# A change to a kernel

A Trainium2 kernel in raw Bass. Each change is traced through the code before it is run; then its result is given, and at the end why.

## The inputs

The reference program's inputs, by name, type and shape:

~~~text
L0_attn_x: float32 [16, 256, 128]
L0_attn_Wq: float32 [128, 128]
L0_attn_bq: float32 [128]
L0_attn_Wk: float32 [128, 128]
L0_attn_bk: float32 [128]
L0_attn_Wv: float32 [128, 128]
L0_attn_bv: float32 [128]
L0_attn_Wo: float32 [128, 128]
L0_attn_bo: float32 [128]
L0_ffn_gate_w: float32 [32, 128]
L0_ffn_gate_bias: float32 [32]
L0_ffn_expert_gate: float32 [32, 64, 128]
L0_ffn_expert_up: float32 [32, 64, 128]
L0_ffn_expert_down: float32 [32, 128, 64]
L0_ffn_shared_gate: float32 [128, 128]
L0_ffn_shared_up: float32 [128, 128]
L0_ffn_shared_down: float32 [128, 128]
~~~

## The kernel

This version passes the check below. Parts that the changes do not touch are left out, as marked.

~~~python
import concourse.bass as bass
from concourse import mybir
from contextlib import ExitStack
TOKENS, DIM = 4096, 128
SEQ, HEADS, HEAD_DIM = 256, 16, 8
EXPERTS, INTER = 32, 64
EXPERT_GROUPS, TOP_K, TOP_GROUPS = 4, 8, 2
ROUTED_SCALING = 2.5
LN_EPS = 1e-5
GROUP = 512
GROUPS = TOKENS // GROUP
TILES = GROUP // 128
SEQS = GROUP // SEQ
CHUNK = 64
CHUNKS = SEQ // CHUNK
QUADS = HEADS // 4
BLOCKS = EXPERTS * INTER // 128 + 1
ROUTED = BLOCKS - 1
# ... lines 19 to 29 stand in the diff
                         up_d, down_d, const_d, out_d):
    F32, F32R = mybir.dt.float32, mybir.dt.float32r
    ALU = mybir.AluOpType
    ACT = mybir.ActivationFunctionType
    AX = mybir.AxisListType
    ctx = ExitStack()
    with ctx:
        def sb(name, shape, dt=F32):
            return ctx.enter_context(nc.sbuf_tensor(name, shape, dt))
        def sem(name):
            return ctx.enter_context(nc.semaphore(name))
# ... lines 41 to 45 left out
        ident, block_mask, tri = views["ident"], views["block"], views["tri"]
        head_ones, lower, in_quad = views["ones"], views["lower"], views["head"]
        attn_w = sb("attn_w", [128, 4 * DIM + EXPERTS])
        wqT, wkT, wvT, woT = (attn_w[:, i * DIM:(i + 1) * DIM] for i in range(4))
# ... lines 50 to 60 left out
        neg_half = sb("neg_half", [128, TILES])
        NC = SEQS * CHUNKS
        xT = sb("xT", [128, NC, 2, CHUNK])
        xT_once = xT[:, :, 0, :]
        qT, kT = sb("qT", [128, GROUP]), sb("kT", [128, GROUP])
        k_sum = sb("k_sum", [128, GROUP])
# ... lines 67 to 70 left out
        probs = sb("probs", [128, SEQS, QUADS, CHUNKS, 2, CHUNK])
        inv_den = sb("inv_den", [128, TILES * HEADS])
        inv_wide = sb("inv_wide", [128, TILES * HEADS, HEAD_DIM])
        inv_denT = sb("inv_denT", [128, GROUP])
        attnT = sb("attnT", [128, GROUP])
        x_tok = sb("x_tok", [128, TILES, DIM])
        resid = sb("resid", [128, TILES, DIM])
# ... lines 78 to 84 stand in the diff
        x1_lo = [sb(f"x1_lo{u}", [128, GROUP], F32R) for u in range(2)]
        NE = TILES * EXPERTS
        NG = TILES * EXPERT_GROUPS
        exp_neg = sb("exp_neg", [128, NE])
# ... lines 89 to 94 left out
        masked = sb("masked", [128, NE])
        top_vals = sb("top_vals", [128, TILES, 8])
        replaced = sb("replaced", [128, NE])
        weight_sum = sb("weight_sum", [128, TILES])
# ... lines 99 to 107 stand in the diff
        var2, rstd2 = sb("var2", [128, TILES]), sb("rstd2", [128, TILES])
        neg_mean2, shift2 = sb("neg_mean2", [128, TILES]), sb("shift2", [128, TILES])
        out_sb = sb("out_sb", [128, TILES, DIM])
        raw = weight_wide[:, :, :].rearrange("p b t -> p (b t)")
        gate_raw, up_raw, down_raw = (raw[:, i * BLOCKS * 128:(i + 1) * BLOCKS * 128] for i in range(3))
        weight_d = nc.dram_tensor("weight_d", (2, EXPERTS, GROUP), F32).ap()
        banks = [ctx.enter_context(nc.psum_tensor(f"bank{i}", [128, 512], F32)) for i in range(8)]
        up_banks = banks[0:3]
        y_bank = banks[3]
        mid_banks = banks[4:6]
        work_bank = banks[6]
        o_bank = banks[7]
        seq_banks = (o_bank, work_bank)
        apart, const_loaded, zeroed, w_attn_loaded = (sem(n) for n in ("apart", "const_loaded", "zeroed", "w_attn_loaded"))
        gate_loaded, up_loaded, down_loaded, gate_split, up_split, down_split, setup_chain = (
            sem(n) for n in ("gate_loaded", "up_loaded", "down_loaded", "gate_split", "up_split", "down_split", "setup_chain"))
        bias_mm, bias_done, xT_loaded, q_proj = (sem(n) for n in ("bias_mm", "bias_done", "xT_loaded", "q_proj"))
        q_exp, k_proj, k_exp, q_masked = (sem(n) for n in ("q_exp", "k_proj", "k_exp", "q_masked"))
        v_proj, v_copied, kT_turned = (sem(n) for n in ("v_proj", "v_copied", "kT_turned"))
        kT_copied, kv_ready, kv_copied, k_scanned = (sem(n) for n in ("kT_copied", "kv_ready", "kv_copied", "k_scanned"))
        qk_sum_done, scores_ready, probs_done, o_ready = (sem(n) for n in ("qk_sum_done", "scores_ready", "probs_done", "o_ready"))
        den_ready, inv_done, inv_widened, inv_turned = (sem(n) for n in ("den_ready", "inv_done", "inv_widened", "inv_turned"))
# ... lines 130 to 136 stand in the diff
        gated_done, down_done, y_copied = (sem(n) for n in ("gated_done", "down_done", "y_copied"))
        vector_weighted, pool_weighted = (sem(n) for n in ("vector_weighted", "pool_weighted"))
        hidden_hi_done, vector_lo_done, pool_lo_done = (sem(n) for n in ("hidden_hi_done", "vector_lo_done", "pool_lo_done"))
# ... lines 140 to 145 stand in the diff
            return reached(len(blocks) * g + sum(i <= n for i in blocks))
        def schedule(slot, eng):
            def run(slots, g, u, **what):
                for n in slots:
                    slot(n, g, u, **what)
            every, head, rest = range(SLOTS), range(HEAD_SLOTS), range(HEAD_SLOTS, SLOTS)
            run(every, -2, 0, ffn=False, mid=False, front=True, tail=False)
# ... lines 153 to 166 left out
        def _(sp):
# ... lines 168 to 178 left out
            sp.dma_start(gate_raw, up_d[:, 0:BLOCKS * 128]).then_inc(gate_loaded, 16)
            sp.dma_start(up_raw, up_d[:, BLOCKS * 128:2 * BLOCKS * 128]).then_inc(up_loaded, 16)
            sp.dma_start(down_raw, down_d).then_inc(down_loaded, 16)
            def slot(n, g, u, ffn, mid, front, tail):
                m = g + 1
                if mid and n == 0:
                    at = address(m * GROUP)
                    sp.wait_ge(x_bias_done, reached(m))
                    sp.sem_inc(apart, 1)
                    sp.dma_start(x_tok[:, :, :], x_d[bass.ds(at, GROUP), :].rearrange("(a p) c -> p a c", p=128)
                                 ).then_inc(x_tok_loaded, 16)
                    sp.wait_ge(v_proj, reached(SEQS * (m + 1)))
                    sp.sem_inc(apart, 1)
# ... lines 192 to 198 stand in the diff
                    sp.sem_inc(apart, 1)
                    sp.dma_start(out_d[bass.ds(at, GROUP), :].rearrange("(a p) c -> p a c", p=128),
                                 out_sb[:, :, :]).then_inc(out_stored, 16)
                if mid and n == 14:
                    for p in range(PIECES):
                        sp.wait_ge(wide_loaded[p], reached(32 * m))
                        sp.sem_inc(apart, 1)
                    sp.wait_ge(weightT_copied, reached(m + 1))
                    sp.sem_inc(apart, 1)
                    sp.dma_start(weight_d[1 - u], weightT[:, :]).then_inc(weight_written, 16)
                    for p in range(PIECES - 1):
                        load_wide(p, m, 1 - u)
            def load_wide(p, g, u):
                sp.wait_ge(weight_written, reached(16 * (g + 1)))
                sp.sem_inc(apart, 1)
# ... lines 214 to 228 left out
        def _(pe):
            def mm(out, lhsT, rhs, start=True, stop=True, **k):
                return nc.tensor.matmul(out, lhsT, rhs, start=start, stop=stop, **k)
# ... lines 232 to 234 left out
            def up(n, g, u):
# ... lines 236 to 241 left out
                cols = slice(128 * n, 128 * n + 128)
                for k, hi, lo, ready in ((2 * n, gate_hi, gate_lo, g_ready), (2 * n + 1, up_hi, up_lo, u_ready)):
                    before = k - 3
                    if before < 0:
                        before = {0: 2 * BLOCKS - 1, 1: 2 * BLOCKS - 3, 2: 2 * BLOCKS - 2}[k]
                        base = BLOCKS * (g - 1)
                    else:
                        base = BLOCKS * g
                    if before % 2:
                        pe.wait_ge(gated_done, reached(base + before // 2 + 1))
                    else:
                        pe.wait_ge(silu_done, reached(base + before // 2 + 1))
# ... lines 254 to 256 left out
                    mm(out, lo[:, cols], x1_hi[u][:, :], start=False).then_inc(ready, 1)
            def down(n, g):
                if n in POOL_LOWS:
                    pe.wait_ge(pool_lo_done, through(POOL_LOWS, n, g))
                else:
                    pe.wait_ge(vector_lo_done, through(VECTOR_LOWS, n, g))
                if isinstance(g, int) and g == 0 and n == 0:
# ... lines 264 to 270 stand in the diff
                   ).then_inc(down_done, 1)
            def scores(m, pair):
                b, q = divmod(2 * pair, QUADS)
                if pair == 0:
# ... lines 275 to 281 stand in the diff
                    t = slice(b * SEQ + c * CHUNK, b * SEQ + (c + 1) * CHUNK)
                    for half in range(2):
                        for i in range(2):
                            rows = slice(32 * (q + i), 32 * (q + i) + 32)
                            last = mm(mid_banks[i][64 * half:64 * half + 64, 128 * c:128 * c + 128],
                                      kT[rows, t], q_heads[rows, half:4:2, t])
                            if c == CHUNKS - 1 and half == 1:
                                last.then_inc(scores_ready, 1)
            def between_chunks(m, b):
                if b == 0:
                    pe.wait_ge(k_exp, reached(m + 1))
                    pe.wait_ge(q_exp, reached(m + 1))
                    pe.wait_ge(kv_copied, reached(SEQS * (m + 1)))
# ... lines 295 to 298 left out
            def within_chunks(m, b):
                pe.wait_ge(probs_done, reached(SEQS * QUADS * m + QUADS * (b + 1)))
                for c in range(CHUNKS):
                    t = slice(b * SEQ + c * CHUNK, b * SEQ + (c + 1) * CHUNK)
                    for pair in range(2):
                        for q in range(QUADS):
                            v = v_pair[:, (b * CHUNKS + c) * QUADS + q, 2 * pair:2 * pair + 2, :]
                            last = mm(o_bank[32 * q:32 * q + 32, t], v, probs[:, b, q, c, pair, :],
                                      start=False, stop=pair == 1, skip_group_check=True)
                if b == SEQS - 1:
                    last.then_inc(o_ready, 1)
            def slot(n, g, u, ffn, mid, front, tail):
                m, f = g + 1, g + 2
                if tail and n == 0:
# ... lines 313 to 327 stand in the diff
                    for i in range(TILES):
# ... lines 329 to 360 stand in the diff
                    for i in range(TILES):
                        last = mm(mid_banks[0][:, EXPERTS * i:EXPERTS * (i + 1)],
# ... lines 363 to 370 stand in the diff
                        if b == 0:
                            pe.wait_ge(k_exp, reached(f + 1))
                        else:
                            pe.wait_ge(q_exp, reached(f + 1))
                        for c in range(CHUNKS):
# ... lines 376 to 417 stand in the diff
        @block.scalar
        def _(act):
            act.wait_ge(w_attn_loaded, 32)
            def high_part(n, g):
                if n in POOL_WEIGHTED:
# ... lines 423 to 440 stand in the diff
                    last = nc.scalar.activation(dst[:, i, :], rows[:, i, :], ACT.Identity,
                                                scale=rstd[:, i:i + 1], bias=shift[:, i:i + 1])
# ... lines 443 to 472 stand in the diff
                        if b == 0:
                            act.wait_ge(zeroed, 1)
                            act.wait_ge(kv_ready, reached(SEQS * f))
                        first = b * CHUNKS * QUADS
                        for half in range(2):
                            rows, dims = slice(64 * half, 64 * half + 64), slice(HEAD_DIM * half, HEAD_DIM * (half + 1))
                            last = nc.scalar.activation(
                                v_pair[rows, first:first + CHUNKS * QUADS, 0:4:3, dims],
                                seq_banks[b][rows, :].rearrange("p (a j d) -> p a j d", j=2, d=16)[:, :, :, dims], ACT.Copy)
                        last.then_inc(v_copied, 1)
                if front and n == 11:
                    for b in range(SEQS):
                        act.wait_ge(kT_turned, reached(SEQS * f + b + 1))
# ... lines 486 to 509 stand in the diff
                    nc.scalar.activation(exp_neg[:, :], mid_banks[0][:, 0:NE], ACT.Exp, scale=-1.0
                                         ).then_inc(gate_exp, 1)
                if front and n == 8:
                    act.wait_ge(k_proj, reached(f + 1))
                    act.wait_ge(o_ready, reached(f))
                    act.wait_ge(kT_turned, reached(SEQS * f))
                    act.wait_ge(k_scanned, reached(SEQS * f))
                    nc.scalar.activation(kT[:, :], o_bank[:, :], ACT.Exp, bias=attn_cols[:, 1:2]
                                         ).then_inc(k_exp, 1)
# ... lines 519 to 530 left out
                if isinstance(g, int) and g == -2 and n == 14:
                    act.wait_ge(gate_loaded, 16)
                    nc.scalar.activation(gate_hi[:, :], gate_raw, ACT.Copy).then_inc(gate_split, 1)
                if isinstance(g, int) and g == -2 and n == 16:
                    act.wait_ge(up_loaded, 16)
                    nc.scalar.activation(up_hi[:, :], up_raw, ACT.Copy).then_inc(up_split, 1)
                if isinstance(g, int) and g == -1 and n == 1:
                    act.wait_ge(down_loaded, 16)
                    nc.scalar.activation(down_hi[:, :], down_raw, ACT.Copy).then_inc(down_split, 1)
            schedule(slot, act)
        @block.vector
        def _(dve):
            V = nc.vector
            dve.wait_ge(w_attn_loaded, 32)
            V.tensor_copy(bv_wide[:, :], attn_cols[:, 2:3].to_broadcast([128, 128])).then_inc(setup_chain, 1)
            V.memset(neg_half[:, :], -0.5).then_inc(setup_chain, 1)
            dve.sem_inc(resid2_done, 1)
            dve.wait_ge(const_loaded, 48)
            dve.wait_ge(bias_mm, 1)
            V.tensor_tensor(row_bias[:, :], mid_banks[0][:, 0:DIM], row_bias[:, :], ALU.add
# ... lines 551 to 558 stand in the diff
                if n in VECTOR_WEIGHTED:
                    for p in range((n - 1) // PIECE + 1):
                        dve.wait_ge(wide_loaded[p], reached(32 * (g + 1)))
                        dve.sem_inc(apart, 1)
                    V.tensor_tensor(u_bank[:, :], u_bank[:, :], weight_wide[:, n - 1, :], ALU.mult
# ... lines 564 to 570 stand in the diff
                    b, q = divmod(i, QUADS)
                    dve.wait_ge(scores_ready, reached(SEQS * QUADS * m + i + 1))
                    if i == 0:
                        dve.wait_ge(o_ready, reached(m))
                    V.tensor_tensor(probs[:, b, q, :, :, :].rearrange("p c j s -> p (c j) s"),
                                    mid_banks[i % 2][:, :].rearrange("p (c s) -> p c s", s=CHUNK),
# ... lines 577 to 583 stand in the diff
                dve.wait_ge(chain, reached(base + 1))
                dve.sem_inc(apart, 1)
                for i in range(TILES):
# ... lines 587 to 594 stand in the diff
            def by_group(a):
                return a[:, :].rearrange("p (k e) -> p k e", k=NG)
            def linked(ins, m, number):
                ins.then_inc(route_chain, 1)
                dve.wait_ge(route_chain, reached(ROUTE_LINKS * m + number))
                dve.sem_inc(apart, 1)
            def expert_scores(m):
                dve.wait_ge(gate_exp, reached(m + 1))
# ... lines 603 to 628 left out
            def expert_weights(m):
# ... lines 630 to 636 left out
                dve.wait_ge(weight_turned, reached(m))
                linked(V.scalar_tensor_tensor(weight[:, :], replaced[:, :], -2.0e38, score[:, :], ALU.is_lt, ALU.mult), m, 12)
                linked(V.tensor_reduce(weight_sum[:, :], by_tile(weight), AX.X, ALU.add), m, 13)
                linked(V.tensor_scalar(weight_sum[:, :], weight_sum[:, :], 1e-20, 1.0 / ROUTED_SCALING,
                                       ALU.add, ALU.mult), m, 14)
                linked(V.reciprocal(weight_sum[:, :], weight_sum[:, :]), m, 15)
                V.tensor_tensor(by_tile(weight), by_tile(weight),
                                weight_sum[:, :].unsqueeze(2).to_broadcast([128, TILES, EXPERTS]), ALU.mult
# ... lines 645 to 658 stand in the diff
                    V.tensor_tensor(out_sb[:, :, :].rearrange("p a c -> p (a c)"), work_bank[:, :],
# ... lines 660 to 673 stand in the diff
                    group_tops(m)
                if mid and n == 11:
                    masked_experts(m)
# ... lines 677 to 682 stand in the diff
                            dve.wait_ge(o_ready, reached(f))
                        V.tensor_tensor(kv_blocks[:, b, :, :],
# ... lines 685 to 710 stand in the diff
                    low_part(n - 1, g)
            schedule(slot, dve)
        @block.gpsimd
        def _(pool):
            G = nc.gpsimd
# ... lines 716 to 742 stand in the diff
                    pool.wait_ge(bias_done, 1)
# ... lines 744 to 759 stand in the diff
                    pool.wait_ge(u_ready, reached(BLOCKS * (m - 1) + 1))
                    G.tensor_tensor(x1_lo[1 - u][:, :], x1T[:, :], x1_hi[1 - u][:, :].bitcast(F32), ALU.subtract
                                    ).then_inc(x1_lo_done, 1)
                if front and n == 10:
                    pool.wait_ge(k_scanned, reached(SEQS * (f + 1)))
                    pool.wait_ge(q_exp, reached(f + 1))
                    G.tensor_tensor(k_sum[:, :], k_sum[:, :], qT[:, :], ALU.mult).then_inc(qk_sum_done, 1)
# ... lines 767 to 792 left out
def kernel(**inputs):
# ... lines 794 to 800 left out
    def down_layout(routed, shared):
        rows = np.concatenate([shared.T, routed.transpose(0, 2, 1).reshape(EXPERTS * INTER, DIM)], axis=0)
# ... lines 803 to 825 left out
~~~

## The check

Each version is built for the chip and then run in the instruction-level simulator with its race detector on. The run must end, and the outputs must be finite and agree with the reference within bounds. A version can fail by a data race, a semaphore race, a deadlock, NaN or inf, wrong values, a read of memory that it has not written, or a refusal by the build. The simulator fills memory that was never written with NaN and refuses most reads of bytes that still belong to an earlier tile.

## Change 1, to the kernel above

~~~diff
--- before.py
+++ after.py
@@ -19,11 +19,12 @@
 PIECES = 4
 PIECE = ROUTED // PIECES
 SLOTS = BLOCKS
-HEAD_SLOTS = 6
-LAG = 3
-VECTOR_WEIGHTED = (3, 6, 7, 8, 13, 14)
+HEAD_SLOTS = 7
+LAG = 4
+BUFFERS = LAG + 1
+VECTOR_WEIGHTED = (2, 3, 6, 7, 8, 13)
 POOL_WEIGHTED = tuple(n for n in range(1, BLOCKS) if n not in VECTOR_WEIGHTED)
-VECTOR_LOWS = (1, 2, 13)
+VECTOR_LOWS = (1, 7, 13)
 POOL_LOWS = tuple(n for n in range(BLOCKS) if n not in VECTOR_LOWS)
 CONST_COLS = {"ident": 128, "block": 128, "tri": 64, "ones": 16, "lower": 16, "head": 4}
 def attention_moe_kernel(nc, xT_d, x_d, attn_w_d, attn_cols_d, bo_d, gate_bias_d,
@@ -78,7 +79,6 @@
         stats = sb("stats", [128, TILES, 6])
         mean_var = sb("mean_var", [128, TILES, 2])
         var1, rstd1 = sb("var1", [128, TILES]), sb("rstd1", [128, TILES])
-        neg_mean1, shift1 = sb("neg_mean1", [128, TILES]), sb("shift1", [128, TILES])
         x1 = [sb(f"x1_{u}", [128, TILES, DIM]) for u in range(2)]
         x1T = sb("x1T", [128, GROUP])
         x1_hi = [sb(f"x1_hi{u}", [128, GROUP], F32R) for u in range(2)]
@@ -99,9 +99,9 @@
         weight = sb("weight", [128, NE])
         weightT = sb("weightT", [EXPERTS, GROUP])
         weight_wide = sb("weight_wide", [128, ROUTED, GROUP])
-        units = [sb(f"units{i}", [128, GROUP]) for i in range(3)]
-        hidden_hi = [sb(f"hidden_hi{i}", [128, GROUP], F32R) for i in range(3)]
-        hidden_lo = [sb(f"hidden_lo{i}", [128, GROUP], F32R) for i in range(3)]
+        units = [sb(f"units{i}", [128, GROUP]) for i in range(BUFFERS)]
+        hidden_hi = [sb(f"hidden_hi{i}", [128, GROUP], F32R) for i in range(BUFFERS)]
+        hidden_lo = [sb(f"hidden_lo{i}", [128, GROUP], F32R) for i in range(BUFFERS)]
         yT = sb("yT", [128, GROUP])
         stats2 = sb("stats2", [128, TILES, 6])
         mean_var2 = sb("mean_var2", [128, TILES, 2])
@@ -130,7 +130,7 @@
         inv_copied, attn_done, proj_ready, x_tok_loaded = (sem(n) for n in ("inv_copied", "attn_done", "proj_ready", "x_tok_loaded"))
         x_bias_done, resid_done, ln_chain, var1_done = (sem(n) for n in ("x_bias_done", "resid_done", "ln_chain", "var1_done"))
         rstd1_done, x1_done, x1_turned, x1T_copied = (sem(n) for n in ("rstd1_done", "x1_done", "x1_turned", "x1T_copied"))
-        shift1_done, shift2_done = (sem(n) for n in ("shift1_done", "shift2_done"))
+        neg_mean2_done, shift2_done = (sem(n) for n in ("neg_mean2_done", "shift2_done"))
         x1_hi_done, x1_lo_done, gate_ready, gate_exp = (sem(n) for n in ("x1_hi_done", "x1_lo_done", "gate_ready", "gate_exp"))
         route_chain, weight_done, weight_turned, weightT_copied = (sem(n) for n in ("route_chain", "weight_done", "weight_turned", "weightT_copied"))
         weight_written, g_ready, u_ready, silu_done = (sem(n) for n in ("weight_written", "g_ready", "u_ready", "silu_done"))
@@ -140,6 +140,12 @@
         y_turned, resid2_done, ln2_chain, var2_done = (sem(n) for n in ("y_turned", "resid2_done", "ln2_chain", "var2_done"))
         rstd2_done, out_done, out_stored = (sem(n) for n in ("rstd2_done", "out_done", "out_stored"))
         wide_loaded = [sem(f"wide_loaded{p}") for p in range(PIECES)]
+        def held(n):
+            return n % LAG if n < BLOCKS - 1 else LAG
+        def held_before(n, g):
+            if n == BLOCKS - 1:
+                return n, g - 1
+            return (n - LAG, g) if n >= LAG else (BLOCKS - 1 - LAG + n, g - 1)
         def reached(count):
             return max(count, 0) if isinstance(count, int) else count
         def through(blocks, n, g):
@@ -192,7 +198,7 @@
                     load_xT(m + 1)
                 if ffn and n == 1:
                     load_wide(3, g, u)
-                if tail and n == 5:
+                if tail and n == 6:
                     t = g - 1
                     at = address(t * GROUP)
                     sp.wait_ge(out_done, reached(t + 1))
@@ -264,7 +270,7 @@
                     pe.wait_ge(down_split, 2)
                 if n == 0:
                     pe.wait_ge(y_copied, reached(g))
-                cols, h = slice(128 * n, 128 * n + 128), n % 3
+                cols, h = slice(128 * n, 128 * n + 128), held(n)
                 mm(y_bank[:, :], down_hi[:, cols], hidden_hi[h][:, :], start=n == 0, stop=False)
                 mm(y_bank[:, :], down_hi[:, cols], hidden_lo[h][:, :], start=False, stop=False)
                 mm(y_bank[:, :], down_lo[:, cols], hidden_hi[h][:, :], start=False, stop=n == BLOCKS - 1
@@ -275,7 +281,6 @@
                     pe.wait_ge(k_exp, reached(m + 1))
                     pe.wait_ge(q_masked, reached(m + 1))
                     pe.wait_ge(inv_done, reached(m + 1))
-                    pe.wait_ge(weightT_copied, reached(m))
                 else:
                     pe.wait_ge(probs_done, reached(SEQS * QUADS * m + 2 * pair))
                 for c in range(CHUNKS):
@@ -313,15 +318,20 @@
                     down(BLOCKS - LAG, g - 1)
                 if ffn:
                     up(n, g, u)
+                if mid and n == 6:
+                    pe.wait_ge(x1_done, reached(m + 1))
+                    pe.wait_ge(inv_copied, reached(m + 1))
+                    for i in range(TILES):
+                        last = nc.tensor.transpose(mid_banks[1][:, 128 * i:128 * i + 128],
+                                                   x1[1 - u][:, i, :], ident)
+                    last.then_inc(x1_turned, 1)
                 if tail and 0 < n < LAG:
                     down(BLOCKS - LAG + n, g - 1)
                 if ffn and n >= LAG:
                     down(n - LAG, g)
                 if mid and n == 0:
-                    scores(m, 3)
+                    within_chunks(m, 0)
                 if mid and n == 1:
-                    within_chunks(m, 0)
-                if mid and n == 2:
                     between_chunks(m, 1)
                     pe.wait_ge(inv_widened, reached(m + 1))
                     pe.wait_ge(probs_done, reached(SEQS * QUADS * (m + 1)))
@@ -329,32 +339,21 @@
                         wide = inv_wide[:, HEADS * i:HEADS * (i + 1), :].rearrange("p h d -> p (h d)")
                         last = nc.tensor.transpose(mid_banks[1][:, 128 * i:128 * i + 128], wide, ident)
                     last.then_inc(inv_turned, 1)
-                if mid and n == 3:
+                if mid and n == 2:
                     within_chunks(m, 1)
-                if tail and n == 3:
+                if tail and n == 4:
                     t = g - 1
-                    pe.wait_ge(kv_copied, reached(SEQS * min(t + 3, GROUPS) if isinstance(t, int) else SEQS * (t + 3)))
+                    pe.wait_ge(weightT_copied, reached(min(t + 2, GROUPS) if isinstance(t, int) else t + 2))
                     pe.wait_ge(y_copied, reached(t + 1))
                     for i in range(TILES):
                         last = nc.tensor.transpose(work_bank[:, 128 * i:128 * i + 128],
                                                    yT[:, 128 * i:128 * i + 128], ident)
                     last.then_inc(y_turned, 1)
-                if mid and n == 4:
+                if mid and n == 3:
                     pe.wait_ge(attn_done, reached(m + 1))
                     for i in range(TILES):
                         last = mm(mid_banks[0][:, 128 * i:128 * i + 128], attnT[:, 128 * i:128 * i + 128], woT)
                     last.then_inc(proj_ready, 1)
-                if mid and n == 6:
-                    pe.wait_ge(x1_done, reached(m + 1))
-                    pe.wait_ge(inv_copied, reached(m + 1))
-                    for i in range(TILES):
-                        last = nc.tensor.transpose(mid_banks[1][:, 128 * i:128 * i + 128],
-                                                   x1[1 - u][:, i, :], ident)
-                    last.then_inc(x1_turned, 1)
-                if front and n == 6:
-                    pe.wait_ge(attn_done, reached(f))
-                    pe.wait_ge(xT_loaded, reached(16 * (f + 1)))
-                    mm(o_bank[:, :], wkT, xT_once).then_inc(k_proj, 1)
                 if mid and n == 7:
                     pe.wait_ge(x1T_copied, reached(m + 1))
                     pe.wait_ge(resid_done, reached(m + 1))
@@ -363,8 +362,11 @@
                                   x1T[:, 128 * i:128 * i + 128], gate_wT)
                     last.then_inc(gate_ready, 1)
                 if front and n == 7:
+                    pe.wait_ge(attn_done, reached(f))
+                    pe.wait_ge(xT_loaded, reached(16 * (f + 1)))
+                    mm(o_bank[:, :], wkT, xT_once).then_inc(k_proj, 1)
                     pe.wait_ge(resid2_done, reached(f - 1))
-                    pe.wait_ge(kv_copied, reached(SEQS * f))
+                    pe.wait_ge(weightT_copied, reached(f - 1))
                     mm(work_bank[:, :], wqT, xT_once).then_inc(q_proj, 1)
                 if front and n == 9:
                     for b in range(SEQS):
@@ -376,42 +378,43 @@
                             x = xT[:, b * CHUNKS + c, :, :].rearrange("p j t -> p (j t)")
                             last = mm(seq_banks[b][:, 128 * c:128 * c + 128], x, wvT)
                         last.then_inc(v_proj, 1)
-                if front and n == 10:
+                if front and n == 9:
                     if isinstance(g, int) and g == -2:
                         pe.wait_ge(const_loaded, 48)
+                        pe.wait_ge(bias_done, 1)
+                    pe.wait_ge(gate_exp, reached(f))
+                    pe.wait_ge(x1_hi_done, reached(f))
+                    pe.sem_inc(apart, 1)
                     for b in range(SEQS):
-                        pe.wait_ge(v_copied, reached(SEQS * f + b + 1))
-                        pe.sem_inc(apart, 1)
                         for c in range(CHUNKS - 1):
                             k = kT[:, b * SEQ + c * CHUNK:b * SEQ + (c + 1) * CHUNK]
-                            last = nc.tensor.transpose(seq_banks[b][0:CHUNK, 128 * c:128 * c + 128], k, ident)
+                            last = nc.tensor.transpose(mid_banks[b][0:CHUNK, 128 * c:128 * c + 128], k, ident)
                         last.then_inc(kT_turned, 1)
                 if front and n == 11:
                     for b in range(SEQS):
+                        pe.wait_ge(v_copied, reached(SEQS * f + b + 1))
                         pe.wait_ge(kT_copied, reached(SEQS * f + b + 1))
                         for c in range(CHUNKS - 1):
                             first = (b * CHUNKS + c) * QUADS
                             last = mm(seq_banks[b][:, 128 * c:128 * c + 128], k_twice[:, b, c, :],
                                       v_pair[:, first:first + QUADS, 0:4:3, :])
                         last.then_inc(kv_ready, 1)
-                if mid and n == 13:
-                    pe.wait_ge(weight_done, reached(m + 1))
-                    pe.wait_ge(x1_hi_done, reached(m + 1))
-                    for i in range(TILES):
-                        last = nc.tensor.transpose(mid_banks[1][0:EXPERTS, 128 * i:128 * i + 128],
-                                                   weight[:, EXPERTS * i:EXPERTS * (i + 1)], ident)
-                    last.then_inc(weight_turned, 1)
-                if front and n == 13:
-                    if isinstance(f, int) and f == 0:
-                        pe.wait_ge(bias_done, 1)
+                if front and n == 12:
                     pe.wait_ge(qk_sum_done, reached(f + 1))
-                    pe.wait_ge(gate_exp, reached(f))
+                    pe.wait_ge(kT_copied, reached(SEQS * (f + 1)))
                     for i in range(TILES):
                         last = mm(mid_banks[0][:, HEADS * i:HEADS * i + HEADS],
                                   k_sum[:, 128 * i:128 * i + 128], head_ones)
                     last.then_inc(den_ready, 1)
-                if front and n >= 14:
-                    scores(f, n - 14)
+                if mid and n == 13:
+                    pe.wait_ge(weight_done, reached(m + 1))
+                    pe.wait_ge(kv_copied, reached(SEQS * min(m + 2, GROUPS) if isinstance(m, int) else SEQS * (m + 2)))
+                    for i in range(TILES):
+                        last = nc.tensor.transpose(work_bank[0:EXPERTS, 128 * i:128 * i + 128],
+                                                   weight[:, EXPERTS * i:EXPERTS * (i + 1)], ident)
+                    last.then_inc(weight_turned, 1)
+                if front and n >= 13:
+                    scores(f, n - 13)
                 if front and n == 16:
                     between_chunks(f, 0)
             schedule(slot, pe)
@@ -423,18 +426,18 @@
                     act.wait_ge(pool_weighted, through(POOL_WEIGHTED, n, g))
                 else:
                     act.wait_ge(gated_done, reached(BLOCKS * g + n + 1))
-                act.wait_ge(down_done, reached(BLOCKS * g + (n - 2 if n >= 3 else {0: -1, 1: 0, 2: -2}[n])))
-                nc.scalar.activation(hidden_hi[n % 3][:, :], units[n % 3][:, :], ACT.Copy
+                before, in_group = held_before(n, g)
+                act.wait_ge(down_done, reached(BLOCKS * in_group + before + 1))
+                nc.scalar.activation(hidden_hi[held(n)][:, :], units[held(n)][:, :], ACT.Copy
                                      ).then_inc(hidden_hi_done, 1)
             def silu(n, g):
                 act.wait_ge(g_ready, reached(BLOCKS * g + n + 1))
-                before = n - 3 if n >= 3 else {0: 15, 1: 16, 2: 14}[n]
-                in_group = g if n >= 3 else g - 1
+                before, in_group = held_before(n, g)
                 if before in POOL_LOWS:
                     act.wait_ge(pool_lo_done, through(POOL_LOWS, before, in_group))
                 else:
                     act.wait_ge(vector_lo_done, through(VECTOR_LOWS, before, in_group))
-                nc.scalar.activation(units[n % 3][:, :], up_banks[2 * n % 3][:, :], ACT.Silu
+                nc.scalar.activation(units[held(n)][:, :], up_banks[2 * n % 3][:, :], ACT.Silu
                                      ).then_inc(silu_done, 1)
             def normalise(dst, rows, rstd, shift, done):
                 for i in range(TILES):
@@ -443,30 +446,15 @@
                 last.then_inc(done, 1)
             def slot(n, g, u, ffn, mid, front, tail):
                 m, f = g + 1, g + 2
-                if tail and n == 3:
+                if tail and n == 4:
                     t = g - 1
                     act.wait_ge(down_done, reached(BLOCKS * (t + 1)))
                     act.wait_ge(y_turned, reached(t))
                     nc.scalar.activation(yT[:, :], y_bank[:, :], ACT.Copy).then_inc(y_copied, 1)
-                if mid and n == 3:
+                if mid and n == 2:
                     act.wait_ge(inv_turned, reached(m + 1))
                     act.wait_ge(attn_done, reached(m))
                     nc.scalar.activation(inv_denT[:, :], mid_banks[1][:, :], ACT.Copy).then_inc(inv_copied, 1)
-                if tail and n == 5:
-                    act.wait_ge(shift2_done, reached(g))
-                    normalise(out_sb, out_sb, rstd2, shift2, out_done)
-                if mid and n == 6:
-                    act.wait_ge(shift1_done, reached(m + 1))
-                    act.wait_ge(resid2_done, reached(m))
-                    normalise(x1[1 - u], resid, rstd1, shift1, x1_done)
-                if mid and n == 7:
-                    act.wait_ge(x1_turned, reached(m + 1))
-                    act.wait_ge(gate_ready, reached(m))
-                    act.wait_ge(x1_lo_done, reached(m))
-                    nc.scalar.activation(x1T[:, :], mid_banks[1][:, :], ACT.Copy).then_inc(x1T_copied, 1)
-                    act.wait_ge(u_ready, reached(BLOCKS * (m - 1) + 1))
-                    nc.scalar.activation(x1_hi[1 - u][:, :], mid_banks[1][:, :], ACT.Copy
-                                         ).then_inc(x1_hi_done, 1)
                 if front and n == 10:
                     for b in range(SEQS):
                         act.wait_ge(v_proj, reached(SEQS * f + b + 1))
@@ -486,24 +474,35 @@
                         for half in range(2):
                             last = nc.scalar.activation(
                                 k_twice[64 * half:64 * half + 64, b, :, :].rearrange("p c t -> p (c t)"),
-                                seq_banks[b][0:CHUNK, 0:128 * (CHUNKS - 1)], ACT.Copy)
+                                mid_banks[b][0:CHUNK, 0:128 * (CHUNKS - 1)], ACT.Copy)
                         last.then_inc(kT_copied, 1)
                 if mid and n == 14:
                     act.wait_ge(weight_turned, reached(m + 1))
                     act.wait_ge(weight_written, reached(16 * m))
                     nc.scalar.activation(weightT[:, :], mid_banks[1][0:EXPERTS, :], ACT.Copy
                                          ).then_inc(weightT_copied, 1)
-                if front and n == 15:
+                if front and n == 14:
                     act.wait_ge(inv_done, reached(f + 1))
                     act.wait_ge(inv_turned, reached(f))
                     nc.scalar.activation(inv_wide[:, :, :], inv_den[:, :].unsqueeze(2).to_broadcast(
                         [128, TILES * HEADS, HEAD_DIM]), ACT.Copy).then_inc(inv_widened, 1)
                 if ffn:
                     silu(n, g)
+                if mid and n == 6:
+                    act.wait_ge(x1_turned, reached(m + 1))
+                    act.wait_ge(gate_ready, reached(m))
+                    act.wait_ge(x1_lo_done, reached(m))
+                    nc.scalar.activation(x1T[:, :], mid_banks[1][:, :], ACT.Copy).then_inc(x1T_copied, 1)
+                    act.wait_ge(u_ready, reached(BLOCKS * (m - 1) + 1))
+                    nc.scalar.activation(x1_hi[1 - u][:, :], mid_banks[1][:, :], ACT.Copy
+                                         ).then_inc(x1_hi_done, 1)
                 if tail and n == 0:
                     high_part(BLOCKS - 1, g - 1)
                 if ffn and n >= 1:
                     high_part(n - 1, g)
+                if tail and n == 6:
+                    act.wait_ge(shift2_done, reached(g))
+                    normalise(out_sb, out_sb, rstd2, shift2, out_done)
                 if mid and n == 8:
                     act.wait_ge(gate_ready, reached(m + 1))
                     act.wait_ge(weight_done, reached(m))
@@ -551,8 +550,8 @@
                             ).then_inc(bias_done, 1)
             def low_part(n, g):
                 dve.wait_ge(hidden_hi_done, reached(BLOCKS * g + n + 1))
-                V.tensor_tensor(hidden_lo[n % 3][:, :], units[n % 3][:, :],
-                                hidden_hi[n % 3][:, :].bitcast(F32), ALU.subtract).then_inc(vector_lo_done, 1)
+                V.tensor_tensor(hidden_lo[held(n)][:, :], units[held(n)][:, :],
+                                hidden_hi[held(n)][:, :].bitcast(F32), ALU.subtract).then_inc(vector_lo_done, 1)
             def gated(n, g):
                 u_bank = up_banks[(2 * n + 1) % 3]
                 dve.wait_ge(u_ready, reached(BLOCKS * g + n + 1))
@@ -564,7 +563,7 @@
                                     ).then_inc(vector_weighted, 1)
                     dve.wait_ge(vector_weighted, through(VECTOR_WEIGHTED, n, g))
                 dve.wait_ge(silu_done, reached(BLOCKS * g + n + 1))
-                V.tensor_tensor(units[n % 3][:, :], u_bank[:, :], units[n % 3][:, :], ALU.mult
+                V.tensor_tensor(units[held(n)][:, :], u_bank[:, :], units[held(n)][:, :], ALU.mult
                                 ).then_inc(gated_done, 1)
             def masked_probs(m, pair):
                 for i in (2 * pair, 2 * pair + 1):
@@ -577,7 +576,7 @@
                                     tri.unsqueeze(1).to_broadcast([128, 2 * CHUNKS, CHUNK]), ALU.mult
                                     ).then_inc(probs_done, 1)
             NORM_LINKS = 2
-            def norm_stats(rows, st, mv, var, neg_mean, chain, base, done):
+            def norm_stats(rows, st, mv, var, chain, base, done):
                 for i in range(TILES):
                     last = V.bn_stats(st[:, i, :], rows[:, i, :])
                 last.then_inc(chain, 1)
@@ -587,8 +586,12 @@
                     last = V.bn_aggr(mv[:, i, :], st[:, i, :])
                 last.then_inc(chain, 1)
                 dve.wait_ge(chain, reached(base + NORM_LINKS))
-                V.tensor_scalar(neg_mean[:, :], mv[:, :, 0], -1.0, None, ALU.mult)
                 V.tensor_scalar(var[:, :], mv[:, :, 1], LN_EPS, None, ALU.add).then_inc(done, 1)
+            def normalise(dst, rows, mv, rstd, done):
+                for i in range(TILES):
+                    last = V.tensor_scalar(dst[:, i, :], rows[:, i, :], mv[:, i, 0:1], rstd[:, i:i + 1],
+                                           ALU.subtract, ALU.mult)
+                last.then_inc(done, 1)
             ROUTE_LINKS = 15
             def by_tile(a):
                 return a[:, :].rearrange("p (a e) -> p a e", a=TILES)
@@ -645,14 +648,23 @@
                                 ).then_inc(weight_done, 1)
             def slot(n, g, u, ffn, mid, front, tail):
                 m, f = g + 1, g + 2
-                if mid and n < 2:
-                    masked_probs(m, 2 + n)
-                if mid and n == 4:
+                if mid and n == 0:
+                    masked_probs(m, 3)
+                if mid and n == 3:
                     dve.wait_ge(o_ready, reached(m + 1))
                     dve.wait_ge(inv_copied, reached(m + 1))
                     dve.wait_ge(proj_ready, reached(m))
                     V.tensor_tensor(attnT[:, :], o_bank[:, :], inv_denT[:, :], ALU.mult).then_inc(attn_done, 1)
-                if tail and n == 4:
+                if mid and n == 4:
+                    dve.wait_ge(proj_ready, reached(m + 1))
+                    dve.wait_ge(x_bias_done, reached(m + 1))
+                    V.tensor_tensor(resid[:, :, :].rearrange("p a c -> p (a c)"), mid_banks[0][:, :],
+                                    resid[:, :, :].rearrange("p a c -> p (a c)"), ALU.add
+                                    ).then_inc(resid_done, 1)
+                    dve.wait_ge(resid_done, reached(m + 1))
+                    dve.wait_ge(rstd1_done, reached(m))
+                    norm_stats(resid, stats, mean_var, var1, ln_chain, NORM_LINKS * m, var1_done)
+                if tail and n == 5:
                     t = g - 1
                     dve.wait_ge(y_turned, reached(t + 1))
                     dve.wait_ge(out_stored, reached(16 * t))
@@ -660,14 +672,9 @@
                                     x1[1 - u][:, :, :].rearrange("p a c -> p (a c)"), ALU.add
                                     ).then_inc(resid2_done, 1)
                 if mid and n == 5:
-                    dve.wait_ge(proj_ready, reached(m + 1))
-                    dve.wait_ge(x_bias_done, reached(m + 1))
-                    V.tensor_tensor(resid[:, :, :].rearrange("p a c -> p (a c)"), mid_banks[0][:, :],
-                                    resid[:, :, :].rearrange("p a c -> p (a c)"), ALU.add
-                                    ).then_inc(resid_done, 1)
-                    dve.wait_ge(resid_done, reached(m + 1))
-                    dve.wait_ge(shift1_done, reached(m))
-                    norm_stats(resid, stats, mean_var, var1, neg_mean1, ln_chain, NORM_LINKS * m, var1_done)
+                    dve.wait_ge(rstd1_done, reached(m + 1))
+                    dve.wait_ge(resid2_done, reached(m))
+                    normalise(x1[1 - u], resid, mean_var, rstd1, x1_done)
                 if mid and n == 9:
                     expert_scores(m)
                 if mid and n == 10:
@@ -677,6 +684,27 @@
                 if mid and n == 12:
                     expert_weights(m)
                 if front and n == 13:
+                    dve.wait_ge(den_ready, reached(f + 1))
+                    dve.wait_ge(inv_widened, reached(f))
+                    V.reciprocal(inv_den[:, :], mid_banks[0][:, 0:TILES * HEADS]).then_inc(inv_done, 1)
+                if front and n >= 14:
+                    masked_probs(f, n - 14)
+                if ffn:
+                    gated(n, g)
+                if tail and n == 5:
+                    t = g - 1
+                    dve.wait_ge(resid2_done, reached(t + 2))
+                    dve.wait_ge(shift2_done, reached(t))
+                    norm_stats(out_sb, stats2, mean_var2, var2, ln2_chain, NORM_LINKS * t, var2_done)
+                    V.tensor_scalar(neg_mean2[:, :], mean_var2[:, :, 0], -1.0, None, ALU.mult).then_inc(neg_mean2_done, 1)
+                if front and n == 9:
+                    dve.wait_ge(k_exp, reached(f + 1))
+                    dve.wait_ge(den_ready, reached(f))
+                    for b in range(SEQS):
+                        k = kT[:, b * SEQ:(b + 1) * SEQ]
+                        V.tensor_tensor_scan(k_sum[:, b * SEQ:(b + 1) * SEQ], k, k, 0.0, ALU.add, ALU.bypass
+                                             ).then_inc(k_scanned, 1)
+                if front and n == 12:
                     for b in range(SEQS):
                         dve.wait_ge(kv_ready, reached(SEQS * f + b + 1))
                         if b == 0:
@@ -685,26 +713,6 @@
                                         seq_banks[b][:, 0:128 * (CHUNKS - 1)].rearrange("p (c d) -> p c d", d=128),
                                         block_mask.unsqueeze(1).to_broadcast([128, CHUNKS - 1, 128]), ALU.mult
                                         ).then_inc(kv_copied, 1)
-                if front and n == 14:
-                    dve.wait_ge(den_ready, reached(f + 1))
-                    dve.wait_ge(inv_widened, reached(f))
-                    V.reciprocal(inv_den[:, :], mid_banks[0][:, 0:TILES * HEADS]).then_inc(inv_done, 1)
-                if front and n >= 15:
-                    masked_probs(f, n - 15)
-                if ffn:
-                    gated(n, g)
-                if tail and n == 4:
-                    t = g - 1
-                    dve.wait_ge(resid2_done, reached(t + 2))
-                    dve.wait_ge(shift2_done, reached(t))
-                    norm_stats(out_sb, stats2, mean_var2, var2, neg_mean2, ln2_chain, NORM_LINKS * t, var2_done)
-                if front and n == 9:
-                    dve.wait_ge(k_exp, reached(f + 1))
-                    dve.wait_ge(den_ready, reached(f))
-                    for b in range(SEQS):
-                        k = kT[:, b * SEQ:(b + 1) * SEQ]
-                        V.tensor_tensor_scan(k_sum[:, b * SEQ:(b + 1) * SEQ], k, k, 0.0, ALU.add, ALU.bypass
-                                             ).then_inc(k_scanned, 1)
                 if tail and n == 0 and BLOCKS - 1 in VECTOR_LOWS:
                     low_part(BLOCKS - 1, g - 1)
                 if ffn and n - 1 in VECTOR_LOWS:
@@ -716,27 +724,36 @@
             G.memset(v_pair[:, :, :, :], 0.0).then_inc(zeroed, 1)
             def low_part(n, g):
                 pool.wait_ge(hidden_hi_done, reached(BLOCKS * g + n + 1))
-                G.tensor_tensor(hidden_lo[n % 3][:, :], units[n % 3][:, :],
-                                hidden_hi[n % 3][:, :].bitcast(F32), ALU.subtract).then_inc(pool_lo_done, 1)
+                G.tensor_tensor(hidden_lo[held(n)][:, :], units[held(n)][:, :],
+                                hidden_hi[held(n)][:, :].bitcast(F32), ALU.subtract).then_inc(pool_lo_done, 1)
             def weighted(n, g):
                 for p in range((n - 1) // PIECE + 1):
                     pool.wait_ge(wide_loaded[p], reached(32 * (g + 1)))
                     pool.sem_inc(apart, 1)
                 pool.wait_ge(gated_done, reached(BLOCKS * g + n + 1))
-                G.tensor_tensor(units[n % 3][:, :], units[n % 3][:, :], weight_wide[:, n - 1, :], ALU.mult
+                G.tensor_tensor(units[held(n)][:, :], units[held(n)][:, :], weight_wide[:, n - 1, :], ALU.mult
                                 ).then_inc(pool_weighted, 1)
-            def rstd_shift(rstd, var, shift, neg_mean, powered, count, done):
-                G.tensor_tensor(rstd[:, :], var[:, :], neg_half[:, :], ALU.pow).then_inc(powered, 1)
-                pool.wait_ge(powered, count)
-                G.tensor_tensor(shift[:, :], neg_mean[:, :], rstd[:, :], ALU.mult).then_inc(done, 1)
             def slot(n, g, u, ffn, mid, front, tail):
                 m, f = g + 1, g + 2
+                if mid and n == 4:
+                    pool.wait_ge(setup_chain, 2)
+                    pool.wait_ge(var1_done, reached(m + 1))
+                    pool.wait_ge(x1_done, reached(m))
+                    G.tensor_tensor(rstd1[:, :], var1[:, :], neg_half[:, :], ALU.pow).then_inc(rstd1_done, 1)
                 if ffn and n in POOL_WEIGHTED:
                     weighted(n, g)
                 if tail and n == 0 and BLOCKS - 1 in POOL_LOWS:
                     low_part(BLOCKS - 1, g - 1)
                 if ffn and n - 1 in POOL_LOWS:
                     low_part(n - 1, g)
+                if tail and n == 6:
+                    t = g - 1
+                    pool.wait_ge(var2_done, reached(t + 1))
+                    pool.wait_ge(out_done, reached(t))
+                    G.tensor_tensor(rstd2[:, :], var2[:, :], neg_half[:, :], ALU.pow).then_inc(rstd2_done, 1)
+                    pool.wait_ge(rstd2_done, reached(t + 1))
+                    pool.wait_ge(neg_mean2_done, reached(t + 1))
+                    G.tensor_tensor(shift2[:, :], neg_mean2[:, :], rstd2[:, :], ALU.mult).then_inc(shift2_done, 1)
                 if mid and n == 1:
                     pool.wait_ge(x_tok_loaded, reached(16 * (m + 1)))
                     pool.wait_ge(x1_done, reached(m))
@@ -744,16 +761,6 @@
                     G.tensor_tensor(resid[:, :, :], x_tok[:, :, :],
                                     row_bias[:, :].unsqueeze(1).to_broadcast([128, TILES, DIM]), ALU.add
                                     ).then_inc(x_bias_done, 1)
-                if tail and n == 4:
-                    t = g - 1
-                    pool.wait_ge(var2_done, reached(t + 1))
-                    pool.wait_ge(out_done, reached(t))
-                    rstd_shift(rstd2, var2, shift2, neg_mean2, rstd2_done, reached(t + 1), shift2_done)
-                if mid and n == 5:
-                    pool.wait_ge(setup_chain, 2)
-                    pool.wait_ge(var1_done, reached(m + 1))
-                    pool.wait_ge(x1_done, reached(m))
-                    rstd_shift(rstd1, var1, shift1, neg_mean1, rstd1_done, reached(m + 1), shift1_done)
                 if mid and n == 7:
                     pool.wait_ge(x1T_copied, reached(m + 1))
                     pool.wait_ge(x1_hi_done, reached(m + 1))
~~~

### Trace

1. The hunks, in order.
- Constants: HEAD_SLOTS 7, LAG 4, BUFFERS 5, new VECTOR_WEIGHTED and VECTOR_LOWS.
- `neg_mean1`, `shift1` go; `units`, `hidden_hi`, `hidden_lo` grow to 5 buffers each.
- `shift1_done` becomes `neg_mean2_done`; `held`, `held_before` are new.
- SP: the output store moves to n == 6.
- PE: `down` uses `held(n)`; `scores` loses `pe.wait_ge(weightT_copied, reached(m))`; the x1 transposes, within/between chunks, y transposes, projection and k_proj move; the kT transposes go to `mid_banks[b]`; den moves to n == 12; the weight transposes go to `work_bank`; scores start at n == 13.
- ACT: the new buffer index; y at 4, inv_denT at 2; x1T copy moved; `k_twice` reads `mid_banks[b]`; inv_wide at 14; normalise of the output at 6. The `weightT` copy is unchanged context.
- DVE: x1 normalisation arrives; resid, stats, inv_den and the kv copy move.
- Pool: rstd1 at n == 4, rstd2/shift2 at n == 6.

2. Buffers. `held` gives 0..3 for n = 0..15 and 4 for n = 16. `held_before(0, g)` is (12, g-1), and 12 % 4 = 0; (3) gives 15, and 15 % 4 = 3; n = 9 gives 5, both in buffer 1; n = 16 gives (16, g-1). Is `hidden_hi` free when rewritten? `high_part` waits `down_done` at `BLOCKS * in_group + before + 1`, which is the down that read this buffer. `units` is free through the low-part wait in `silu`, for either list. Growth is six buffers of 2 KiB; no total can be formed from the printed lines.

3. Down order. PE runs down(13) at tail n = 0 and 14, 15, 16 at n = 1, 2, 3. ACT at tail n == 4 waits `down_done` 17(t+1) and copies y before silu(4). PE's down(0, g) at slot 4 waits `y_copied` g, which that copy supplies. No cycle here.

4. First front pass, g = -2, f = 0. PE 9 turns kT into `mid_banks[0]` and `[1]` after `bias_done`, so the DVE read of `mid_banks[0]` for row_bias is finished. ACT 10 copies v, ACT 11 copies kT. PE 11 waits for both and makes kv. PE 12 waits `qk_sum_done` and `kT_copied` 2 before den overwrites `mid_banks[0]`. DVE 12 copies kv, DVE 13 reciprocates den, PE 13 waits `inv_done` 1 and starts scores pair 0. DVE 14, 15, 16 mask pairs 0, 1, 2, while PE 14, 15, 16 ask for `probs_done` 2, 4, 6. Each is met.

5. Mid of g = -1, m = 0. DVE 0 masks pair 3 (`probs_done` 8). PE 0 needs 4, PE 1 needs 8 and then writes `mid_banks[1]`; ACT 2 copies it; PE 2 finishes o; DVE 3 forms attnT; PE 3 projects; DVE 4 adds and computes statistics; Pool 4 takes the power; DVE 5 normalises; PE 6 transposes x1 after `x1_done` and `inv_copied`; ACT 6 reads that. Does Pool block earlier? It waits `var1_done`, which comes before gated(4) on DVE. The chain runs.

6. The x1 buffer in DVE 5. The tail reads `x1[1 - u]` first in the slot and increments `resid2_done`; the mid part then waits `resid2_done` reached(m). With the initial increment, t = g-1 brings the count to g+1 = m. That closes the reuse. The scalars `mv[:, i, 0:1]` and `rstd[:, i:i+1]` are both fp32 [P,1] in SBUF, legal, and the aggregation is covered by the chain wait.

7. Output side. DVE writes `neg_mean2` after the `shift2_done` t wait, and Pool reads it after `neg_mean2_done` t+1. ACT 6 waits `shift2_done` g, SP 6 waits `out_done`. Closed.

8. Moved kT into mid banks, with f = 1 and m = 0. `mid_banks[0]` was last read by the gate exp, and PE waits `gate_exp` f. `mid_banks[1]` was last read for `x1_hi`, and PE waits `x1_hi_done` f. Closed.

9. The weight transposes. PE, mid n == 13, now writes `work_bank[0:EXPERTS, 128 * i:128 * i + 128]` and increments `weight_turned`. The `kv_copied` wait (2(m+2) = 4 for m = 0) frees `work_bank`. Who reads it? ACT at mid n == 14 still has `nc.scalar.activation(weightT[:, :], mid_banks[1][0:EXPERTS, :], ACT.Copy`, after `weight_turned` m+1. The printed lines show no reader of the transposed weights in `work_bank`.

10. What does ACT find in `mid_banks[1]`? At g = -1, PE has put kT of sequence 1 there (f = 1), partitions 0..63, columns 0..383; columns 384..511 keep x1. Those are finite values but not expert weights. `weight_d` would receive them and every routed block of group 0 would be scaled wrongly.

11. Is the read ordered against PE's next writes there? After `weight_turned`, PE runs `scores(f, n - 13)` with f = 1, pair 0. With i = 1 it writes `mid_banks[1][64 * half:64 * half + 64, 128 * c:...]`, all columns, partitions 0..127, so 0..31 is included. Its waits are `k_exp`, `q_masked` and `inv_done` reached(f+1) = 2. The `weightT_copied` wait was removed in this change. Could `inv_done` order it? DVE 13 increments it after `den_ready` and `inv_widened` reached(1). The latter is ACT's slot 14 of the previous g, long before this read. `q_masked` also has to come before ACT's copy or independently of it: no printed wait on `weightT_copied` stands in that chain, though the lines that increment `q_masked` are left out. PE's next such waits are at tail n == 4 and front n == 7, later.

12. In the other direction, ACT waits only on `weight_turned`, incremented before scores, and on `weight_written` reached(0). The score matmuls follow that increment, so nothing puts them before the copy. Read and write of one bank, same partitions, are unordered. The Trainium skill's page on PSUM says TensorE writing and ScalarE reading one bank × quadrant at once is a collision, and that such accesses must be guarded by semaphore per bank. The same pair recurs for every later m with a front part.

13. Do the masked probs of DVE matter? They read `mid_banks[1]` after `scores_ready`; ACT's read beside DVE's is another unordered access to the bank. It adds to the same fault.

14. Weighing. The schedule shows no cycle in the printed waits, and the buffer renaming closes. The stale source bank in the `weightT` copy gives two consequences: wrong expert weights, and an unordered PE write against an ACT read of `mid_banks[1]` in slots 13/14 of g = -1. The second is met in the run before any output is compared, and a race detector based on ordering reports it whatever the timing. Forecast: a data race on `mid_banks[1]`, with wrong values behind it.

Verdict before the run: it fails with a data race (chance of passing: 2 in 100).

### Result

The version failed with a data race.

~~~text
PsumBankConflict: PSUM bank conflict (core 0): Activation READ(bank5) and the earlier PE WRITE(bank5) both use PSUM bank 5, partitions 0-31, and nothing orders them: the earlier instruction is PE instruction #217 and engine Activation is only synchronized with PE instructions through #207.
Prior Instruction I-666 :  PE Matmult out=[dt.float32@bank5_set+256:[[512, 64], [1, 128]]] in=[dt.float32@q_heads_set+65664:[[2048, 32], [1024, 2], [1, 64]], dt.float32@kT_set+16512:[[512, 32], [1, 64]]] start_tensor_calc=True stop_tensor_calc=True tile_size=(32, 64) tile_position=(32, 0) 
Current Instruction I-2408 : ACT Activation wait:S[weight_written]>=0 out=[dt.float32@weightT_set:[[512, 32], [1, 512]]] in=[dt.float32@bank5_set:[[512, 32], [1, 512]], 0, 1, 0] func=ActivationFunctionType.Copy  update:S[weightT_copied]++1
~~~

## Trying a fix

Steps 9 to 12 already found it. PE #217 is a score matmul writing bank5, `mid_banks[1]`; ACT I-2408 is the `weightT` copy reading it, ordered only through PE #207. The copy must read `work_bank`, where `weight_turned` is produced and `weightT_copied` guards reuse.

~~~diff
--- before.py
+++ after.py
@@ -480,5 +480,5 @@
                     act.wait_ge(weight_turned, reached(m + 1))
                     act.wait_ge(weight_written, reached(16 * m))
-                    nc.scalar.activation(weightT[:, :], mid_banks[1][0:EXPERTS, :], ACT.Copy
+                    nc.scalar.activation(weightT[:, :], work_bank[0:EXPERTS, :], ACT.Copy
                                          ).then_inc(weightT_copied, 1)
                 if front and n == 14:
~~~

ACT now reads what PE transposed, after `weight_turned`. The next writes to `work_bank` wait for `weightT_copied`: count t+2 = g+1 at tail slot 4 and f-1 = g+1 at front slot 7, matching the copy of slot 14 before. `kv_copied` frees the bank beforehand. No space or semaphore is added. The remaining risk is a second fault hidden in the moved slots or left-out lines; a pass is likely. Chance of passing: 88 in 100.

The patched version passed the check.

The pass confirms in the simulator that ACT takes the expert weights from `work_bank` without a conflict; the patched version was not run on a chip. The patch cures the fault: reader and writer now name one bank, and no wait is added. It gives up nothing, since `scores` still runs without the old `weightT_copied` wait. The printed lines show no other read of the expert weights left on the old bank.

## Why change 1 failed

The rule is that two engines must not use one PSUM bank × quadrant unordered; it stands in the Trainium skill's page on PSUM and in the check's message. Before the change, the transposes and the copy both used `mid_banks[1]`, and the wait on `weightT_copied` in `scores` kept the next score matmuls behind the copy.

By that page a chip can raise `PSUM_COLLISION` and return wrong reads; even without overlap the copy would take data that are not expert weights.

The trace in hindsight. The trace's forecast was right, and steps 9 to 12 decided it. Step 11 left `q_masked` open because the lines that increment it are left out; "nothing orders them" settles that for the reported pair. The message names the score write as the earlier access, so the kT and x1 contents that step 10 gives hold only for a copy that runs before the scores. The wrong weights of step 10 and the DVE read beside ACT's in step 13 were not reported, since the run stopped at the conflict. The patched version has neither, because the `weightT` copy no longer reads `mid_banks[1]`. The buffer, `y_copied` and kT checks of steps 2, 3 and 8 agree with its pass in the simulator.

To carry over. When a change moves a PSUM result to another bank, check that its reader names the new bank, and that different engines using one quadrant of either bank are still ordered. The wait that guarded the old bank may go only if no access left there needs it.
